# A change to a kernel

A Trainium2 kernel in raw Bass. Each change is traced through the code before it is run; then its result is given, and at the end why.

## The inputs

From the reference program:

~~~python
kernel_name = 'mk_macaron_d2_jaxref_r8_13ceb9'
~~~

The reference program's inputs, by name, type and shape:

~~~text
L0_attn_x: float32 [8, 256, 128]
L0_attn_w_qkv: float32 [384, 128]
L0_attn_b_qkv: float32 [384]
L0_attn_w_lepe: float32 [128, 1, 3]
L0_attn_b_lepe: float32 [128]
L0_ffn_router_w: float32 [64, 128]
L0_ffn_w_gate: float32 [64, 128, 96]
L0_ffn_w_up: float32 [64, 128, 96]
L0_ffn_w_down: float32 [64, 96, 128]
L0_ffn_ws_gate_up: float32 [128, 192]
L0_ffn_ws_down: float32 [96, 128]
L1_attn_Wq: float32 [128, 1024]
L1_attn_bq: float32 [1024]
L1_attn_Wk: float32 [128, 1024]
L1_attn_Wv: float32 [128, 1024]
L1_attn_Wproj: float32 [1024, 128]
L1_attn_bproj: float32 [128]
L1_attn_Wr: float32 [128, 160]
L1_attn_br: float32 [160]
L1_attn_b_nd: float32 [10, 128]
L1_ffn_Wg: float32 [128, 8]
L1_ffn_bg: float32 [8]
L1_ffn_W1: float32 [8, 128, 512]
L1_ffn_b1: float32 [8, 512]
L1_ffn_W2: float32 [8, 512, 128]
L1_ffn_b2: float32 [8, 128]
~~~

## The kernel

This version passes the check below. Parts that the changes do not touch are left out, as marked.

~~~python
from contextlib import ExitStack
import numpy as np
import concourse.bass as bass
from concourse import mybir
F32 = mybir.dt.float32
BF16 = mybir.dt.bfloat16
F16 = mybir.dt.float16
I32 = mybir.dt.int32
F32R = mybir.dt.float32r
ALU = mybir.AluOpType
ACT = mybir.ActivationFunctionType
AX = mybir.AxisListType
ds = bass.ds
P = 128
BATCH = 8
SEQ = 256
TOKENS = BATCH * SEQ
TILES = TOKENS // P
BLOCK = 512
EPS = 1e-5
E0, TOP0, F0, CAPACITY = 64, 8, 96, 64
# ... lines 22 to 29 left out
    def __init__(self, sem, start=0):
        self.sem, self.n = sem, start
# ... lines 32 to 35 left out
class Core:
    def __init__(self, nc, ctx):
        self.nc, self.ctx, self.sem_ctx = nc, ctx, ctx
        self.stage_sems = []
        self.indirect_sems = [ctx.enter_context(nc.semaphore(f"indirect{i}")) for i in range(12)]
# ... lines 41 to 43 left out
    def sem(self, name):
        s = self.sem_ctx.enter_context(self.nc.semaphore(name))
        self.stage_sems.append(s)
        return s
    def indirect(self, totals):
        own = [(self.indirect_sems[i], self.indirect_counts[i]) for i in range(len(totals))]
# ... lines 50 to 54 left out
class Front:
    K, ROW, REGION = 2, 132, TOKENS
# ... lines 57 to 61 left out
    PASSES = 2 * TOKENS // P + E1 - 1
    TILES_OUT = E1 * TOKENS // P + E1 - 1
    def __init__(self, core, name, ctx, w, fills):
        nc = core.nc
        sb = lambda n, s, d=F32: ctx.enter_context(nc.sbuf_tensor(f"{name}_{n}", s, d))
        sem = lambda n: core.sem(f"{name}_{n}")
        K, group = self.K, self.group
        self.core, self.w, self.fills = core, w, fills
# ... lines 70 to 84 left out
        self.repl = sb("repl", [P, group, 2 * E1])
# ... lines 86 to 105 left out
        self.numbered = sem("numbered")
# ... lines 107 to 117 left out
    def tiles(self, g):
        return slice(self.group * g, self.group * g + self.group)
    def fill(self, pool):
        pool.memset(self.logit[:, :, E1:2 * E1], self.ABSENT).then_inc(self.absent_filled, 1)
        pool.iota(self.offset[:, :], [[self.REGION, E1]], base=0, channel_multiplier=0,
                  allow_small_or_imprecise_dtypes=True).then_inc(self.offset_filled, 1)
    def number(self, pool, g):
        K, G = self.K, self.group
        rows = self.rows[:, g, :, :, :]
        pool.iota(rows[:, :, :, P:P + 1].rearrange("p k t n -> p k (t n)").bitcast(I32), [[1, K], [K, G]],
                  base=K * G * g, channel_multiplier=K * TILES).then_inc(self.numbered, 1)
        pool.memset(rows[:, :, :, P + 1:self.ROW], 0.0).then_inc(self.numbered, 1)
    def scatter(self, pool, g):
        for k in range(self.K):
            for t in range(self.group):
                at = self.slot[:, k, self.group * g + t:self.group * g + t + 1]
# ... lines 134 to 137 left out
    def turn(self, pe, g, out):
        pe.wait_ge(self.xn_ready, self.group * (g + 1))
        for t in range(self.group):
            last = pe.transpose(out[:, P * t:P * t + P], self.rows[:, g, 0, t, 0:P], self.core.ident[:, :])
        return last
# ... lines 143 to 150 left out
        G, core = self.group, self.core
# ... lines 152 to 165 left out
    def route(self, dve, step, g, ps):
        K, G, tiles = self.K, self.group, self.tiles(g)
# ... lines 168 to 181 left out
        dve.sem_inc(self.sel_ready, 1)
    def count(self, dve, step, g):
# ... lines 184 to 191 left out
        dve.sem_inc(self.run_ready, 1)
    def places(self, dve, step, g, ps):
        G, tiles = self.group, self.tiles(g)
# ... lines 195 to 199 left out
        dve.tensor_copy(self.slot[:, :, tiles], self.where[:, :, tiles]).then_inc(self.slots_ready, 1)
# ... lines 201 to 215 left out
    def root(self, dve, step, h):
# ... lines 217 to 224 left out
        if h:
            step(dve.scalar_tensor_tensor(self.shift[:, half], self.mean_var[:, half, 0], -1.0, rstd, ALU.mult, ALU.mult))
            dve.sem_inc(self.root_ready, 1)
# ... lines 228 to 231 left out
    def normalise_by_shift(self, act, g):
        act.wait_ge(self.root_ready, 1)
        for n in range(TILES)[self.tiles(g)]:
            act.activation(self.rows[:, g, 0, n % self.group, 0:P], self.core.x[:, n, :], ACT.Identity,
                           bias=self.shift[:, n:n + 1], scale=self.rstd[:, n:n + 1]).then_inc(self.xn_ready, 1)
    def double(self, act, g):
        act.wait_ge(self.xn_ready, self.group * (g + 1))
        act.activation(self.rows[:, g, 1, :, 0:P], self.rows[:, g, 0, :, 0:P], ACT.Copy).then_inc(self.rows_doubled, 1)
class Early:
# ... lines 241 to 243 left out
    def __init__(self, core):
        nc = core.nc
        self.core = core
        self.loaded = core.sem("early_loaded")
        self.zeroed = core.sem("early_zeroed")
        self.w_high = core.sem("early_high")
# ... lines 250 to 255 left out
        sb = lambda n, s, d=F32: ctx.enter_context(self.core.nc.sbuf_tensor(f"early_{n}", s, d))
# ... lines 257 to 266 left out
        sb = lambda n, s: ctx.enter_context(self.core.nc.sbuf_tensor(f"early_raw_{n}", s, F32))
# ... lines 268 to 309 left out
    def scalar(self, act):
        act.wait_ge(self.loaded, self.LOADS * 16)
        act.wait_ge(self.zeroed, 4)
        for raw, parts in self.cuts:
            high_part(lambda out, in_: act.activation(out, in_, ACT.Copy), parts[0], raw).then_inc(self.w_high, 1)
    def rest(self, eng, i):
        raw, parts = self.cuts[i]
        if not i:
            eng.wait_ge(self.loaded, self.LOADS * 16)
            eng.tensor_scalar(self.bq[:, 1, :], self.bq[:, 0, :], -float(D1) ** -0.5, None, ALU.mult).then_inc(self.prepared, 1)
        eng.wait_ge(self.w_high, i + 1)
        rest_part(eng, parts[1], raw, parts[0]).then_inc(self.w_rest, 1)
class Fills:
# ... lines 323 to 330 left out
    def gpsimd(self, pool):
        pool.memset(self.empty[:, :, 0:P], 0.0).then_inc(self.empty_filled, 1)
        pool.iota(self.empty[:, :, P:Front.ROW].bitcast(I32), [[0, self.ROWS], [0, Front.ROW - P]], base=Front.NOWHERE,
                  channel_multiplier=0).then_inc(self.empty_filled, 1)
# ... lines 335 to 347 left out
    sem, before = sent
    eng.wait_ge(sem, before + n)
def bcast(ap, n):
    return ap.unsqueeze(len(ap.shape)).to_broadcast(list(ap.shape) + [n])
def constants(core):
    nc, ctx = core.nc, core.ctx
    core.x = ctx.enter_context(nc.sbuf_tensor("x", [P, TILES, P], F32))
    core.ident = ctx.enter_context(nc.sbuf_tensor("ident", [P, P], F32))
    core.identb = ctx.enter_context(nc.sbuf_tensor("identb", [P, P], BF16))
    core.tri = ctx.enter_context(nc.sbuf_tensor("tri", [P, P], BF16))
    core.before = ctx.enter_context(nc.sbuf_tensor("before", [P, P], BF16))
    core.ones = ctx.enter_context(nc.sbuf_tensor("ones", [P, P], BF16))
    core.psum = ctx.enter_context(nc.psum_tensor("psum", [P, 8, 512], F32))
    core.bank = [core.psum[:, i, :] for i in range(8)]
    core.const_filled = core.sem("const_filled")
    core.const_ready = core.sem("const_ready")
    def pool(eng):
        eng.memset(core.ident[:, :], 0.0).then_inc(core.const_filled, 1)
        eng.memset(core.identb[:, :], 0.0).then_inc(core.const_filled, 1)
# ... lines 367 to 370 left out
        for m in (core.ident, core.identb):
            eng.affine_select(out=m[:, :], in_=m[:, :], compare_op=ALU.not_equal, fill=1.0,
                              base=0, pattern=[[-1, P]], channel_multiplier=1).then_inc(core.const_ready, 1)
        for m, compare in ((core.tri, ALU.is_ge), (core.before, ALU.is_gt)):
            eng.affine_select(out=m[:, :], in_=m[:, :], compare_op=compare, fill=0.0,
                              base=0, pattern=[[1, P]], channel_multiplier=-1).then_inc(core.const_ready, 1)
    return pool
class LayerNorm:
    def __init__(self, core, ctx, name, xn=None, padded=False):
        nc = core.nc
        self.core, self.padded = core, padded
        sb = lambda n, s, d=F32: ctx.enter_context(nc.sbuf_tensor(f"{name}_{n}", s, d))
# ... lines 383 to 404 left out
        def step(ins):
            dve.wait_ge(c.sem, c.on(ins))
# ... lines 407 to 436 left out
    def take_quarter(self, act, q):
        act.wait_ge(self.turned, q + 1)
        if self.padded:
            act.activation(self.xnT[:, 2 * q:2 * q + 2, 1:SEQ + 1], self.ps[q].rearrange("p (b n) -> p b n", n=SEQ),
                           ACT.Copy).then_inc(self.xnT_ready, 1)
        else:
            act.activation(self.xnT[:, 512 * q:512 * q + 512], self.ps[q][:, :], ACT.Copy).then_inc(self.xnT_ready, 1)
# ... lines 444 to 461 left out
def mixture_one(core, name, ctx, w):
    nc = core.nc
    sb = lambda n, s, d=F32: ctx.enter_context(nc.sbuf_tensor(f"{name}_{n}", s, d))
    bank = core.bank
    K = Front.K
    SLOTS = P
    PASSES, ROW = Front.PASSES, Front.ROW
    FIRST = -(-(K * TOKENS // 2 - E1 * (SLOTS - 1)) // SLOTS)
# ... lines 470 to 492 left out
    ex = sb("ex", [P, TILES, E1])
    total = sb("total", [P, TILES])
    den = sb("den", [P, TILES])
# ... lines 496 to 503 left out
    hT = sb("hT", [P, 2, FC1, SLOTS])
# ... lines 505 to 508 left out
    sem = lambda n: core.sem(f"{name}_{n}")
# ... lines 510 to 534 left out
    def sync(sp):
# ... lines 536 to 547 left out
        def read(first, end, numbers):
            for g, (a, b) in enumerate(GROUPS):
                for i in range(max(a, first), min(b, end)):
                    at = numbers[i - first] if i - first < len(numbers) else number(i)
                    sp.dma_start(xin[:, i:i + 1, :], regions[:, ds(at, 1), :]).then_inc(x_loaded[g], 16)
# ... lines 553 to 560 left out
        for s in range(YBUF):
            wait_sent(sp, y_sent[s], 16 * len(range(s, PASSES, YBUF)))
# ... lines 563 to 569 left out
    def gpsimd(pool):
# ... lines 571 to 576 left out
        pool.iota(fill[:, :], [[SLOTS, FULL]], base=0, channel_multiplier=0,
                  allow_small_or_imprecise_dtypes=True).then_inc(lower_ready, 1)
        pool.iota(tile_number[:, :], [[1, PASSES]], base=0, channel_multiplier=0,
                  allow_small_or_imprecise_dtypes=True).then_inc(lower_ready, 1)
        pool.memset(taken[:, E1:E1 + 1], 0.0).then_inc(lower_ready, 1)
        pool.wait_ge(lower_filled, 1)
        pool.affine_select(out=lower[:, :, :], in_=lower[:, :, :], compare_op=ALU.is_gt, fill=0.0,
                           base=0, pattern=[[1, E1], [-1, E1]], channel_multiplier=0).then_inc(lower_ready, 1)
        fr.fills.wait(pool)
        pool.wait_ge(fr.numbered, 2 * fr.groups)
# ... lines 587 to 596 left out
    def tensor(pe):
        def turned(g):
            fr.turn(pe, g, bank[g]).then_inc(fr.turned, 1)
# ... lines 600 to 603 left out
        def count(half):
# ... lines 605 to 625 left out
        def turn(i):
            g = next(g for g, (_, end) in enumerate(GROUPS) if i < end)
            pe.wait_ge(x_loaded[g], 16 * (GROUPS[g][1] - GROUPS[g][0]))
            if i >= 2:
                pe.wait_ge(xT_ready, i - 1)
            else:
                pe.wait_ge(fr.slots_ready, 3 + i)
            pe.transpose(bank[6 + i % 2][:, 0:P], xin[:, i, 0:P], core.ident[:, :]).then_inc(x_turned, 1)
# ... lines 634 to 664 left out
    def scalar(act):
        def take(g):
# ... lines 667 to 669 left out
            act.activation(fr.xnT[:, :], bank[g], ACT.Copy).then_inc(fr.xnT_ready, 1)
# ... lines 671 to 683 left out
        act.activation(ex[:, :, :], ex[:, :, :], ACT.Exp).then_inc(exp_done, 1)
# ... lines 685 to 692 left out
        for q in (2, 3):
            act.wait_ge(back_loaded[q], 16)
            for k in range(K):
                for t in range(4 * q, 4 * q + 4):
                    act.activation(back[:, t, k, :], back[:, t, k, :], ACT.Copy,
                                   scale=weight[:, k, t:t + 1]).then_inc(back_scaled, 1)
    def vector(dve):
        c_ = Chain(chain)
        def step(ins):
            dve.wait_ge(c_.sem, c_.on(ins))
# ... lines 703 to 712 left out
        def places_in_list(first, n):
            own = slice(first, first + n)
# ... lines 715 to 734 left out
        def other_tiles():
            n, own = PASSES - FIRST, slice(FIRST, PASSES)
# ... lines 737 to 746 left out
            dve.tensor_copy(tile_expert[:, own], tile_sum[0:1, own]).then_inc(experts_ready, 1)
# ... lines 748 to 759 left out
        def take_weights(i):
# ... lines 761 to 763 left out
            dve.tensor_copy(wt[i % WBUF][:, :], w_all[:, ds(e, 1), :].rearrange("p a n -> p (a n)")).then_inc(copied, 1)
# ... lines 765 to 780 left out
        dve.tensor_tensor(ex[:, :, :], fr.logit[:, :, 0:E1], bcast(fr.most[:, :], E1), ALU.subtract).then_inc(shifted, 1)
# ... lines 782 to 813 left out
        dve.sem_inc(weight_ready, 1)
        for q in range(2):
# ... lines 816 to 821 left out
            dve.sem_inc(x_final, 1)
        for q in (2, 3):
# ... lines 824 to 827 left out
            dve.sem_inc(x_final, 1)
    return dict(sync=sync, gpsimd=gpsimd, tensor=tensor, scalar=scalar, vector=vector)
def mixture_zero(core, name, ctx, w):
    nc = core.nc
    sb = lambda n, s, d=F32: ctx.enter_context(nc.sbuf_tensor(f"{name}_{n}", s, d))
    ln = LayerNorm(core, ctx, name)
    bank = core.bank
    PAIRS = E0 // 2
    WP = 4
    WE = 4
    WSLOTS = 10
    QUADS = E0 // WE
    CE = BLOCK // CAPACITY
    CHUNKS = E0 // CE
# ... lines 842 to 847 stand in the diff
    number_loaded = sb("number_loaded", [P, CAPACITY])
    number = sb("number", [P, 2, CAPACITY, WP], BF16)
    wgu = [sb(f"wgu{i}", [P, WE, 2 * F0]) for i in range(WSLOTS)]
    wd = [sb(f"wd{i}", [F0, WE, P]) for i in range(WSLOTS)]
    RAISED_X, RAISED_W = 4096.0, 32768.0
    REPLACED = -3.0e38
    ex = sb("ex", [P, TILES, E0])
    repl = sb("repl", [P, TILES, E0])
    mask_all = sb("mask", [P, 1 + TILES, E0], BF16)
    two_all = sb("two", [P, 2 + TILES, E0], BF16)
    four = sb("four", [P, TILES, E0], BF16)
    mask = mask_all[:, 1:1 + TILES, :]
    two = two_all[:, 2:2 + TILES, :]
    place = sb("place", [P, TILES + 1, E0], BF16)
    top = sb("top", [P, TILES, TOP0])
    over = sb("over", [P, TILES, TOP0])
# ... lines 864 to 889 stand in the diff
    logits_done = sem("logits_done")
    topped = sem("topped")
    over_ready = sem("over_ready")
# ... lines 893 to 896 left out
    w_high = sem("w_high")
    w_cut = sem("w_cut")
# ... lines 899 to 905 left out
    sh_h = sem("sh_h")
    sh_y = sem("sh_y")
# ... lines 908 to 918 left out
    hT_ready = sem("hT_ready")
    y_done = sem("y_done")
    ys_ready = sem("ys_ready")
# ... lines 922 to 931 stand in the diff
    def turned_bank(q):
        return bank[5 + q % 2][0:F0, 0:2 * P]
    def ys_group(g):
# ... lines 935 to 940 stand in the diff
        return chunk.rearrange("p (n j) -> p j n", j=WP)[:, j, :]
    def sync(sp):
        sp.dma_start(wr[:, :], w["router"]).then_inc(loaded, 16)
        sp.dma_start(wsgu[:, :], w["ws_gate_up"]).then_inc(loaded, 16)
        sp.dma_start(wsd[:, :], w["ws_down"]).then_inc(loaded, 16)
# ... lines 946 to 951 left out
            sp.dma_start(wd[s][:, :, :], w["down"][:, WE * q:WE * q + WE, :]).then_inc(w_loaded[s], 16)
    def gpsimd(pool):
        pool.memset(zeros[:, :], 0.0).then_inc(filled, 1)
# ... lines 955 to 964 stand in the diff
            pe.wait_ge(ln.xnT_ready, q + 1)
            for i in range(4 * q, 4 * q + 4):
                last = pe.matmul(bank[4 + i // 8][:, E0 * (i % 8):E0 * (i % 8) + E0], ln.xnT[:, P * i:P * i + P],
# ... lines 968 to 974 left out
        def shared(q):
            gate, up = shared_banks[q]
            xq = ln.xnT[:, BLOCK * q:BLOCK * q + BLOCK]
            pe.matmul(gate[0:F0, :], wsgu[:, 0:F0], xq, start=True, stop=True)
            pe.matmul(up[0:F0, :], wsgu[:, F0:2 * F0], xq, start=True, stop=True).then_inc(sh_gu, 1)
        shared(0)
        shared(1)
        pe.wait_ge(filled, 4)
        pe.wait_ge(mask_ready, 1)
        for h in range(2):
# ... lines 985 to 987 left out
            for back in range(1, end, 4):
                begin = max(first, back)
                last = pe.matmul(bank[6 + h][:, E0 * (begin - first):], core.ones[:, :],
# ... lines 991 to 1002 left out
        pe.wait_ge(sh_h, 2)
        for k in range(HALF):
            clear(chunk_bank[k])
        pe.wait_ge(sh_h, 3)
# ... lines 1007 to 1014 stand in the diff
                pe.wait_ge(sh_h, 4)
                for k in range(HALF, 2 * HALF):
                    if k == 2 * HALF - 1:
                        pe.wait_ge(xt_ready, 1)
                    clear(chunk_bank[k])
            with pe.Fori(0, n) as t:
                for k in range(HALF):
                    pe.wait_ge(s_made[half], t * HALF + (k + 1))
                    for i in range(2):
                        pe.matmul(chunk_bank[half * HALF + k], xpart[:, i, ds(t, 1), :].rearrange("p t n -> p (t n)"), S16[:, k, :],
# ... lines 1025 to 1032 stand in the diff
                close(chunk_bank[half * HALF + k]).then_inc(gathered, 1)
        close(bank[4]).then_inc(gathered, 1)
        def gate_up(q):
            s = q % WSLOTS
# ... lines 1037 to 1040 left out
            for j in range(2):
                for i in range(2):
                    at = P * (2 * q + j) + CAPACITY * i
                    last = pe.matmul(gate_up_bank(q)[CAPACITY * i:CAPACITY * i + CAPACITY, j, :],
                                     XT[:, at:at + CAPACITY], wgu[s][:, 2 * j + i, :], start=True, stop=True)
            last.then_inc(gu_done, 1)
        def turn_hidden(q):
# ... lines 1048 to 1052 left out
            for j in range(2):
                last = pe.transpose(turned_bank(q)[:, P * j:P * j + P], hidden[:, q % 2, j, :], core.ident[:, :])
            last.then_inc(h_turned, 1)
        def down(q):
# ... lines 1057 to 1063 left out
            for j in range(2):
                for i in range(2):
                    at = P * (2 * (q % 2) + j)
                    last = pe.matmul(y_bank(g)[CAPACITY * i:CAPACITY * i + CAPACITY, at:at + P],
                                     hiddenT[:, q % 2, P * j + CAPACITY * i:P * j + CAPACITY * i + CAPACITY],
                                     wd[q % WSLOTS][:, 2 * j + i, :], start=True, stop=True)
            last.then_inc(y_done, 1)
        def shared_out(q):
            pe.wait_ge(xt_ready, HALF + 3)
# ... lines 1073 to 1079 stand in the diff
                gate_up(q)
            if 1 <= q < QUADS + 1:
                turn_hidden(q - 1)
            if q >= 2:
                down(q - 2)
# ... lines 1085 to 1119 stand in the diff
        ln.deviation(act)
        for q in range(4):
            act.wait_ge(ln.xn_ready, 4 * (q + 1))
            act.activation(xpart[:, 0, 4 * q:4 * q + 4, :], ln.xn[:, 4 * q:4 * q + 4, :], ACT.Copy,
                           scale=RAISED_X).then_inc(x_high, 1)
            ln.take_quarter(act, q)
        for h in range(2):
            tiles = slice(8 * h, 8 * h + 8)
            act.wait_ge(topped, h + 1)
            for t in range(8):
                last = act.activation(ex[:, 8 * h + t, :], bank[4 + h][:, E0 * t:E0 * t + E0], ACT.Exp,
# ... lines 1131 to 1144 stand in the diff
                           chunk_bank[k].rearrange("p (n j) -> p n j", j=WP), ACT.Copy,
                           scale=1.0 / RAISED_X).then_inc(xt_ready, 1)
        for k in range(HALF + 2):
            take_chunk(k)
        def round_outputs(g):
            act.wait_ge(ys_ready, g + 1)
            p = slice(WP * g, WP * g + WP)
            high_part(copy, ypart[:, p, 0, :], ys_group(g)).then_inc(y_rounded, 1)
        for q in range(QUADS):
# ... lines 1154 to 1156 left out
            act.activation(gate[:, q % 2, :, :], gate_up_bank(q)[:, :, 0:F0], ACT.Silu).then_inc(silu_done, 1)
            if q < 2:
                take_chunk(HALF + 2 + q)
            if q >= 4 and q % 2 == 0:
# ... lines 1161 to 1171 stand in the diff
        def step(ins):
            dve.wait_ge(c.sem, c.on(ins))
        dve.wait_ge(loaded, 64)
        for e in range(2):
            last = dve.tensor_copy(number[:, e, :, :], bcast(number_loaded[:, :], WP))
# ... lines 1177 to 1183 stand in the diff
            dve.scalar_tensor_tensor(xq, bank[7].rearrange("p (t n) -> p t n", n=P), 0.5, xq,
                                     ALU.mult, ALU.add).then_inc(sh_added, 1)
        for q in range(4):
            dve.wait_ge(x_high, q + 1)
            tiles = slice(4 * q, 4 * q + 4)
            dve.scalar_tensor_tensor(xpart[:, 1, tiles, :], ln.xn[:, tiles, :], RAISED_X, xpart[:, 0, tiles, :],
                                     ALU.mult, ALU.subtract).then_inc(x_cut, 1)
# ... lines 1191 to 1197 stand in the diff
            dve.wait_ge(logits_done, 2 * h + 2)
            lg = bank[4 + h].rearrange("p (t e) -> p t e", e=E0)
            for t in range(8):
                last = dve.max(top[:, 8 * h + t, :], lg[:, t, :])
            step(last)
            dve.tensor_scalar(most[:, tiles], top[:, tiles, 0], -1.0, None, ALU.mult)
            for t in range(8):
                last = dve.match_replace(repl[:, 8 * h + t, :], top[:, 8 * h + t, :], lg[:, t, :], REPLACED)
            step(last)
            dve.sem_inc(topped, 1)
            step(dve.tensor_scalar(mask[:, tiles, :], repl[:, tiles, :], 0.5 * REPLACED, None, ALU.is_lt))
        dve.wait_ge(filled, 4)
        step(dve.tensor_tensor(two, mask, mask_all[:, 0:TILES, :], ALU.add))
        step(dve.tensor_tensor(four[:, :, :], two, two_all[:, 0:TILES, :], ALU.add))
        dve.sem_inc(mask_ready, 1)
        dve.tensor_tensor(over[:, :, :], top[:, :, :], bcast(most[:, :], TOP0), ALU.add).then_inc(over_ready, 1)
        cut_weights(0)
        dve.wait_ge(counted, 1)
        for h in range(2):
            ranks = bank[6 + h].rearrange("p (t e) -> p t e", e=E0)
            tiles = slice(8 * h, 8 * h + 8)
            in_pairs = lambda ap: ap.rearrange("p t (k j e) -> p (t k) e j", j=WP, e=2)
            for e in range(2):
                dve.scalar_tensor_tensor(place[:, tiles, :].rearrange("p t (k e j) -> p (t k) e j", j=WP, e=2)[:, :, e, :],
                                         in_pairs(ranks)[:, :, e, :], 1.0,
                                         in_pairs(mask[:, tiles, :])[:, :, e, :], ALU.add, ALU.mult)
# ... lines 1224 to 1236 stand in the diff
                                     here.unsqueeze(2).to_broadcast([P, 2, CAPACITY, WP]),
                                     number[:, :, :, :], ALU.is_equal)
        for half in range(2):
            if half:
                dve.wait_ge(gathered, HALF)
            with dve.Fori(0, n) as t:
                for k in range(HALF):
# ... lines 1244 to 1251 stand in the diff
        step(last)
        dve.sem_inc(wslot_ready, 1)
        dve.wait_ge(over_done, 1)
        step(dve.tensor_reduce(den[:, :], over[:, :, :], AX.X, ALU.add))
        step(dve.reciprocal(den[:, :], den[:, :]))
        step(dve.tensor_scalar(den[:, :], den[:, :], 0.5, None, ALU.mult))
        def take_hidden(q):
# ... lines 1259 to 1261 left out
            dve.tensor_tensor(hidden[:, q % 2, :, :], gate[:, q % 2, :, :], gate_up_bank(q)[:, :, F0:2 * F0],
# ... lines 1263 to 1268 left out
        def take_outputs(g):
            dve.wait_ge(y_done, 2 * g + 2)
            p = slice(WP * g, WP * g + WP)
            if g >= YRING:
# ... lines 1273 to 1278 stand in the diff
            if q >= 1:
                take_turned(q - 1)
            if q >= 4 and q % 2 == 0:
# ... lines 1282 to 1304 stand in the diff
VW = 32
def attention_zero(core, name, ctx, w):
    nc = core.nc
    sb = lambda n, s, d=F32: ctx.enter_context(nc.sbuf_tensor(f"{name}_{n}", s, d))
    sem = lambda n: core.sem(f"{name}_{n}")
    ln = LayerNorm(core, ctx, name, padded=True)
    bank = core.bank
    SCALE = float(1.0 / np.sqrt(D0))
    HW = 32
    PARTS = 3 * D0
    STEPS = H0 // 2
# ... lines 1316 to 1354 left out
    filled = sem("filled")
# ... lines 1356 to 1388 left out
    FIRST, END = -3 * STEPS - 1, BATCH * STEPS + 4
# ... lines 1390 to 1416 left out
    def rope(eng, b, step):
        s = b % 2
        src = elu[s][:, :, :].rearrange("p t (h d) -> p t h d", d=D0)
        turn = rot[s][:, :, :].rearrange("p t (h d) -> p t h d", d=D0)
# ... lines 1421 to 1427 left out
    def stacks(eng, b, step):
# ... lines 1429 to 1436 left out
        for a, m in enumerate((q, k)):
            full = z[s][:, 2 * a:2 * a + 2, :].rearrange("p t (h d) -> p (t h) d", d=D0)
            at = 2 * D0 if a == 0 else D0
            last = rest_part(eng, m[:, :, at:at + D0], full, m[:, :, 0:D0])
        return last
    def gpsimd(pool):
        c = Chain(pool_chain)
        def step(ins):
            pool.wait_ge(c.sem, c.on(ins))
# ... lines 1446 to 1453 left out
        pool.memset(ln.xnT[:, :, 0:SEQ + 2:SEQ + 1], 0.0).then_inc(filled, 1)
        for m in stack:
            pool.memset(m[:, :, :, :, PARTS:HW].rearrange("p a t h d -> p (a t h) d"), 0.0).then_inc(filled, 1)
        step(pool.memset(head[:, :], 0.0))
        for part in range(2):
            ins = pool.affine_select(out=head[:, :].rearrange("p (g j) -> p g j", j=HG),
                                     in_=head[:, :].rearrange("p (g j) -> p g j", j=HG), compare_op=ALU.not_equal,
                                     fill=1.0, base=-H0 * part, pattern=[[-HG, GROUPS], [-HW - 1, HG]],
                                     channel_multiplier=1)
# ... lines 1463 to 1474 left out
        for i, last in ((0, 0), (1, P - 1)):
            pool.memset(edge[:, i, last:last + 1], 1.0).then_inc(filled, 1)
        for m in Vs:
            pool.memset(m[:, :, :, D0 + 1:VW].rearrange("p t h d -> p (t h) d"), 0.0).then_inc(filled, 1)
            pool.memset(m[:, :, :, D0:D0 + 1].rearrange("p t h d -> p (t h) d"), 1.0).then_inc(filled, 1)
# ... lines 1480 to 1500 left out
    def tensor(pe):
# ... lines 1502 to 1505 left out
        def project(b):
# ... lines 1507 to 1509 left out
            if b == 0:
                pe.wait_ge(loaded, 3 * 16)
                pe.wait_ge(filled, 1)
# ... lines 1513 to 1521 left out
        def turn_stack(b, v):
# ... lines 1523 to 1526 left out
            if b == 0 and v == 0:
                pe.wait_ge(filled, 3)
# ... lines 1529 to 1537 left out
        def values_and_convolution(b):
            i = value_bank(b)
            claim(i)
            if b == 0:
                pe.wait_ge(v_prep_ready, 1)
                pe.wait_ge(filled, 5)
            pe.wait_ge(ln.xnT_ready, b // 2 + 1)
            out = bank[i].rearrange("p (a t n) -> p a t n", a=2, t=2)
            for t in range(2):
                at = 1 + P * t
# ... lines 1548 to 1599 left out
        def values(m):
# ... lines 1601 to 1604 left out
            if m == 0:
                pe.wait_ge(filled, 11)
# ... lines 1607 to 1653 left out
    def scalar(act):
        def copy(out, in_):
            return act.activation(out, in_, ACT.Copy)
        def exponentials(b):
# ... lines 1658 to 1662 left out
            act.activation(flat, bank[i], ACT.Relu, scale=-1.0).then_inc(neg_ready, 1)
            act.wait_ge(neg_ready, b + 1)
            act.activation(flat, flat, ACT.Exp, scale=-1.0).then_inc(exp_ready, 1)
# ... lines 1666 to 1679 left out
        def probabilities(b, u):
# ... lines 1681 to 1684 left out
            act.activation(PT[m % 4][:, :, :, :].rearrange("p j t n -> p j (t n)"),
                           core.psum[:, 2 + 2 * (u % 2):4 + 2 * (u % 2), :], ACT.Exp, scale=SCALE).then_inc(p_ready, 1)
# ... lines 1687 to 1689 left out
        copy(select[:, :, :], bcast(head[:, :], P)).then_inc(select_ready, 1)
        ln.take_quarter(act, 0)
        for n in range(FIRST, END):
            i, u = place(n)
            if n == FIRST + 1:
                ln.take_quarter(act, 1)
                act.wait_ge(rows_done, 1)
                copy(lepe_rows[:, :, :].rearrange("p j n -> p (j n)"), bank[VB]).then_inc(rows_ready, 1)
# ... lines 1698 to 1707 left out
    def vector(dve):
        ln.vector(dve)
        c = Chain(chain)
        def step(ins):
            dve.wait_ge(c.sem, c.on(ins))
# ... lines 1713 to 1756 left out
        def finish(m):
# ... lines 1758 to 1764 left out
            dve.tensor_tensor(attn[:, :, :, :], o[:, :, :, 0:D0], bcast(rden[:, :, :], D0), ALU.mult).then_inc(o_read, 1)
# ... lines 1766 to 1792 left out
def attention_one(core, name, ctx, w):
    nc = core.nc
    sb = lambda n, s, d=F32: ctx.enter_context(nc.sbuf_tensor(f"{name}_{n}", s, d))
    ln = LayerNorm(core, ctx, name)
    bank = core.bank
# ... lines 1798 to 1807 left out
    G = sb("G", [P, 2, H1, SPAN])
# ... lines 1809 to 1813 left out
    SLOTS = 4
# ... lines 1815 to 1819 left out
    sums = sb("sums", [P, SLOTS, 2])
# ... lines 1821 to 1842 left out
    STEPS = ([("R", 0), ("QK", 0)], [("G", 0), ("G", 1), ("QK", 1)], [("G", 2), ("G", 3), ("QK", 2)],
             [("G", 4), ("G", 5), ("QK", 3)], [("G", 6), ("G", 7), ("QK", 4)],
             [("QK", 5), ("V", 0)], [("QK", 6), ("V", 1), ("V", 2)], [("QK", 7), ("V", 3)])
    FIRST = ([("R", 0)] + [("G", j) for j in range(4)] + [("QK", 0), ("QK", 1)] + [("G", j) for j in range(4, 8)]
# ... lines 1847 to 1855 left out
    def at(b, kind):
        return pieces[b, kind]
    def wait_piece(eng, b, *kind):
        _, i, n = at(b, kind)
        eng.wait_ge(piece_read[i], n + 1)
    def by_act(kind):
        which, j = kind
# ... lines 1863 to 1884 left out
    def gpsimd(pool):
        pool.memset(RT[:, :, :], 0.0).then_inc(zeroed, 1)
        def split(b):
            if b >= 2:
                pool.wait_ge(piece_done, at(b - 1, ("R", 0))[0])
# ... lines 1890 to 1920 left out
    def tensor(pe):
        ln.turn_quarter(pe, 0)
        early.wait_split(pe)
        def piece(b, kind):
            which, j = kind
            s = b % 2
            _, i, used = at(b, kind)
# ... lines 1928 to 1953 left out
        def tables(b, u):
            pair = [k for k in STEPS[u] if k[0] == "G"]
# ... lines 1956 to 1978 left out
        def turn(b, c):
            for i in range(2):
                n = b * H1 + 2 * c + i
                pe.wait_ge(pn_ready, n + 1)
                if n >= 2:
                    pe.wait_ge(pT_ready, n - 1)
                for j in range(3):
                    last = pe.transpose(bank[2 + i][:, P * j:P * j + P], pr[:, n % SLOTS, P * j:P * j + P],
                                        core.ident[:, :])
                last.then_inc(p_turned, 1)
# ... lines 1989 to 2036 left out
    def store_piece(eng, is_act, b, kind):
        which, j = kind
        s = b % 2
        g, i, _ = at(b, kind)
        out = bank[PIECE_BANKS[i]]
        copy = (lambda dst, src: eng.activation(dst, src, ACT.Copy)) if is_act else eng.tensor_copy
# ... lines 2043 to 2067 left out
    def scalar(act):
        ln.deviation(act)
        ln.take_quarter(act, 0)
        def probabilities(n):
# ... lines 2072 to 2077 left out
            act.activation(pr[:, o, P:3 * P], L[:, o, P:3 * P], ACT.Exp, bias=least[:, o, 1:2], scale=-1.0,
                           accum_out=sums[:, o, 1:2]).then_inc(p_ready, 1)
# ... lines 2080 to 2107 left out
    def vector(dve):
        ln.statistics(dve)
        ln.normalise(dve, 0)
        def logits(b, h):
# ... lines 2112 to 2118 left out
            S = bank[h % 2]
# ... lines 2120 to 2131 left out
        def add(b):
            dve.wait_ge(out_done, b + 1)
            dve.wait_ge(x_biased, b + 1)
            xb = core.x[:, 2 * b:2 * b + 2, :]
            dve.tensor_tensor(xb, xb, bank[7][:, 0:SEQ].rearrange("p (t n) -> p t n", n=P), ALU.add).then_inc(out_added, 1)
# ... lines 2137 to 2151 left out
def build(nc, w, out, stages):
    with ExitStack() as ctx:
        core = Core(nc, ctx)
        core.out_rows = out.rearrange("(t p) d -> p t d", p=P)
# ... lines 2156 to 2158 left out
        core.fills = {name: OneFill(fills, i) for i, name in enumerate(("f1", "g1"))}
        core.early = Early(core)
# ... lines 2161 to 2183 left out
        def _(sp):
# ... lines 2185 to 2197 left out
        def _(pool):
# ... lines 2199 to 2227 left out
    step = np.exp(np.arange(0, D0, 2, dtype=np.float32) * np.float32(-np.log(10000.0) / D0))
# ... lines 2229 to 2264 left out
~~~

## The check

Each version is built for the chip and then run in the instruction-level simulator with its race detector on. The run must end, and the outputs must be finite and agree with the reference within bounds. A version can fail by a data race, a semaphore race, a deadlock, NaN or inf, wrong values, a read of memory that it has not written, or a refusal by the build. The simulator fills memory that was never written with NaN and refuses most reads of bytes that still belong to an earlier tile. The race detector takes semaphore waits and drains, with what follows from them, as order. Queue order serves between TensorE's matmuls and transposes, except in the row-tile case below; on another engine it does not order a compute instruction's write after an earlier compute instruction's read, whatever the distance. It also counts as data races, when nothing orders them, two engines on one PSUM bank and 32-partition quadrant, reads included; two matmuls from different row tiles of one tiling mode into one bank and quadrant; and two Pool instructions in which different Q7 cores both read or both write the same 16 partitions, the cores being counted from each operand's start partition. A wait on an engine's compute instruction covers its earlier compute instructions. Most reads of SBUF or PSUM bytes last written under another tensor's name are refused, padding included.

## Change 1, to the kernel above

~~~diff
--- before.py
+++ after.py
@@ -842,6 +842,7 @@
     HALF = CHUNKS // 2
     RING = 4
     SHARED_AT = (3, 6, 9, 12)
+    MADE_AT = (10, 11, 13, 14)
     wr = sb("wr", [P, E0])
     wsgu = sb("wsgu", [P, 2 * F0])
     wsd = sb("wsd", [F0, P])
@@ -864,26 +865,34 @@
     most = sb("most", [P, TILES])
     den = sb("den", [P, TILES])
     room = sb("room", [1, 2, TILES])
-    count_f = sb("count_f", [1, 1])
-    count = sb("count", [1, 1], I32)
+    count_f = sb("count_f", [1, 2])
+    count = sb("count", [1, 2], I32)
     zeros = sb("zeros", [P, BLOCK], BF16)
     xpart = sb("xpart", [P, 2, TILES, P], F16)
-    wpart = sb("wpart", [P, TILES, E0, 2], F16)
+    wpart = sb("wpart", [P, TILES, PAIRS, 6], F16)
+    WIDTH = 5
+    halves_of = lambda tiles, i: wpart[:, tiles, :, 0:4].rearrange("p t q (e i) -> p (t q) e i", i=2)[:, :, :, i]
+    in_pair = lambda ap: ap.rearrange("p t (q e) -> p (t q) e", e=2)
+    token = sb("token", [P, TILES])
+    PASS = 8
+    PASSES = TILES // PASS
+    own_token = sb("own_token", [P, PASSES + 1, PAIRS])
     S16 = sb("S", [P, RING, BLOCK], F16)
     S = S16[:, :, :].bitcast(BF16)
     XT = sb("XT", [P, E0 * CAPACITY])
     act_s = XT[0:F0, HALF * BLOCK:2 * HALF * BLOCK].rearrange("p (q n) -> p q n", n=BLOCK)
     wboth = sb("wboth", [P, PAIRS, 2])
     wslot = sb("wslot", [P, PAIRS])
-    hT = sb("hT", [F0, 4, BLOCK])
+    tables = [repl[:, :, :].rearrange("p t e -> p (t e)"), ex[:, :, :].rearrange("p t e -> p (t e)")]
+    hT = [tables[q // 2][0:F0, BLOCK * (q % 2):BLOCK * (q % 2) + BLOCK] for q in range(4)]
+    pass_token, sums = tables
     gate = sb("gate", [P, 2, 2, F0])
     hidden = sb("hidden", [P, 2, 2, F0])
     hiddenT = sb("hiddenT", [F0, 2, 2 * P])
     YRING = 2
     ys = sb("ys", [P, YRING * WP, P])
     ypart = sb("ypart", [P, PAIRS, 2, P])
-    ST = sb("ST", [P, RING, BLOCK])
-    summed = sb("summed", [P, P])
+    ST = sb("ST", [P, RING, PASS * P])
     sem = lambda n: core.sem(f"{name}_{n}")
     loaded = sem("loaded")
     filled = sem("filled")
@@ -922,10 +931,11 @@
     y_rounded = sem("y_rounded")
     y_cut = sem("y_cut")
     c_made = sem("c_made")
-    c_turned = sem("c_turned")
-    st_ready = sem("st_ready")
+    numbered = sem("numbered")
     combined = sem("combined")
-    sum_read = sem("sum_read")
+    first_summed = sem("first_summed")
+    sums_ready = sem("sums_ready")
+    sums_turned = sem("sums_turned")
     x_added = sem("x_added")
     def gate_up_bank(q):
         return bank[1 + q % 2][:, 0:4 * F0].rearrange("p (j n) -> p j n", n=2 * F0)
@@ -935,6 +945,8 @@
         return ys[:, WP * (g % YRING):WP * (g % YRING) + WP, :]
     def y_bank(g):
         return bank[3 + g % 2]
+    sum_bank = [bank[6], bank[7]]
+    BACK = [(0, slice(0, 4)), (3, slice(4, 6)), (4, slice(6, 8))]
     chunk_bank = [bank[i] for i in (0, 1, 2, 3, 5, 6, 7, 0)]
     shared_banks = [(bank[i], bank[i + 1]) for i in (0, 2, 4, 6)]
     def pair(chunk, j):
@@ -955,10 +967,18 @@
         pool.memset(place[:, TILES, :], 0.0).then_inc(filled, 1)
         pool.memset(mask_all[:, 0:1, :], 0.0).then_inc(filled, 1)
         pool.memset(two_all[:, 0:2, :], 0.0).then_inc(filled, 1)
+        pool.iota(token[:, :], [[P, TILES]], base=1, channel_multiplier=1,
+                  allow_small_or_imprecise_dtypes=True).then_inc(filled, 1)
+        pool.wait_ge(filled, 5)
+        pool.tensor_copy(wpart[:, :, :, 4], bcast(token[:, :], PAIRS)).then_inc(filled, 1)
         for g in range(PAIRS // WP):
             pool.wait_ge(y_rounded, g + 1)
             p = slice(WP * g, WP * g + WP)
             rest_part(pool, ypart[:, p, 1, :], ys_group(g), ypart[:, p, 0, :]).then_inc(y_cut, 1)
+            if g == 1:
+                pool.wait_ge(sh_y, 2)
+                pool.iota(pass_token, [[1, PASS * P]], base=1, channel_multiplier=0,
+                          allow_small_or_imprecise_dtypes=True).then_inc(numbered, 1)
     def tensor(pe):
         pe.wait_ge(loaded, 64)
         def logits(q):
@@ -1007,8 +1027,10 @@
         clear(bank[4])
         pe.wait_ge(x_cut, 4)
         pe.wait_ge(w_cut, 2)
+        pe.wait_ge(filled, 6)
         pe.wait_ge(count_ready, 1)
         n = pe.value_load(count[0:1, 0:1], min_val=1, max_val=TILES)
+        passes = pe.value_load(count[0:1, 1:2], min_val=1, max_val=PASSES)
         for half in range(2):
             pe.sem_inc(s_used[half], RING)
             if half:
@@ -1025,8 +1047,8 @@
                                   start=False, stop=False, skip_group_check=True)
                     for j in range(WP):
                         p = (half * HALF + k) * WP + j
-                        rhs = wpart[:, ds(t, 1), 2 * p:2 * p + 2, :].rearrange("p t e i -> p (t e i)")
-                        last = pe.matmul(bank[4][:, 4 * p:4 * p + 4], pair(S16[:, k, :], j), rhs,
+                        rhs = wpart[:, ds(t, 1), p, 0:WIDTH].rearrange("p t i -> p (t i)")
+                        last = pe.matmul(bank[4][:, WIDTH * p:WIDTH * p + WIDTH], pair(S16[:, k, :], j), rhs,
                                          start=False, stop=False, skip_group_check=True)
                     last.then_inc(s_used[half], 1)
             for k in range(HALF):
@@ -1073,7 +1095,7 @@
             if q:
                 pe.wait_ge(sh_added, q)
             for t in range(4):
-                last = pe.matmul(bank[7][:, P * t:P * t + P], hT[:, q, P * t:P * t + P], wsd[:, :], start=True, stop=True)
+                last = pe.matmul(bank[7][:, P * t:P * t + P], hT[q][:, P * t:P * t + P], wsd[:, :], start=True, stop=True)
             last.then_inc(sh_y, 1)
         for q in range(QUADS + 2):
             if q < QUADS:
@@ -1085,35 +1107,30 @@
             if q in SHARED_AT:
                 shared_out(SHARED_AT.index(q))
         pe.wait_ge(ys_ready, PAIRS // WP)
-        pe.sem_inc(combined, RING)
-        pe.sem_inc(sum_read, 1)
-        pe.sem_inc(c_turned, RING)
-        pe.sem_inc(st_ready, RING)
-        with pe.Fori(0, n) as t:
-            def turn(k):
-                pe.wait_ge(c_made, t * CHUNKS + (k + 1))
-                pe.wait_ge(st_ready, t * CHUNKS + (k + 1))
-                for j in range(WP):
-                    last = pe.transpose(bank[k % RING].bitcast(BF16)[:, P * j:P * j + P],
-                                        pair(S[:, k % RING, :], j), core.identb[:, :])
-                last.then_inc(c_turned, 1)
-            def combine(k):
-                pe.wait_ge(st_ready, t * CHUNKS + (k + RING + 1))
-                pe.wait_ge(y_cut, k + 1)
-                if k == 0:
-                    pe.wait_ge(sum_read, t + 1)
-                for j in range(WP):
-                    p = k * WP + j
-                    last = pe.matmul(bank[6][:, 0:2 * P], ST[:, k % RING, P * j:P * j + P].bitcast(F32R),
-                                     ypart[:, p, :, :].rearrange("p i n -> p (i n)").bitcast(F32R),
-                                     start=(p == 0), stop=(p == PAIRS - 1))
-                last.then_inc(combined, 1)
-            turn(0)
-            turn(1)
-            for k in range(CHUNKS):
-                if k + 2 < CHUNKS:
-                    turn(k + 2)
-                combine(k)
+        pe.sem_inc(x_added, PASS)
+        with pe.Fori(0, passes) as t:
+            def add(p, g):
+                for i in range(2):
+                    last = pe.matmul(sum_bank[g], ypart[:, p, i, :].bitcast(F32R),
+                                     ST[:, p % RING, BLOCK * g:BLOCK * g + BLOCK].bitcast(F32R),
+                                     start=(p == 0 and i == 0), stop=(p == PAIRS - 1 and i == 1))
+                return last
+            for p in range(PAIRS):
+                pe.wait_ge(y_cut, p // WP + 1)
+                pe.wait_ge(c_made, t * PAIRS + (p + 1))
+                last = add(p, 0)
+                if p < PAIRS - RING:
+                    add(p, 1).then_inc(combined, 1)
+            last.then_inc(first_summed, 1)
+            for p in range(PAIRS - RING, PAIRS):
+                add(p, 1).then_inc(combined, 1)
+            pe.wait_ge(x_added, t * PASS + PASS)
+            for i, (b, tiles) in enumerate(BACK):
+                pe.wait_ge(sums_ready, t * len(BACK) + (i + 1))
+                for k in range(tiles.start, tiles.stop):
+                    at = P * (k - tiles.start)
+                    last = pe.transpose(bank[b][:, at:at + P], sums[:, P * k:P * k + P], core.ident[:, :])
+                last.then_inc(sums_turned, 1)
     def scalar(act):
         def copy(out, in_):
             return act.activation(out, in_, ACT.Copy)
@@ -1131,14 +1148,14 @@
                                       bias=most[:, 8 * h + t:8 * h + t + 1])
             last.then_inc(exp_done, 1)
             act.wait_ge(exp_done, h + 1)
-            act.activation(wpart[:, tiles, :, 0], ex[:, tiles, :], ACT.Copy, scale=RAISED_W).then_inc(w_high, 1)
+            act.activation(halves_of(tiles, 0), in_pair(ex[:, tiles, :]), ACT.Copy, scale=RAISED_W).then_inc(w_high, 1)
         act.wait_ge(over_ready, 1)
         act.activation(over[:, :, :], over[:, :, :], ACT.Exp).then_inc(over_done, 1)
         for q in range(4):
             act.wait_ge(sh_gu, q + 1)
             act.activation(act_s[:, q, :], shared_banks[q][0][0:F0, :], ACT.Silu).then_inc(sh_silu, 1)
         act.wait_ge(count_ready, 1)
-        n = act.value_load(count[0:1, 0:1], min_val=1, max_val=TILES)
+        passes = act.value_load(count[0:1, 1:2], min_val=1, max_val=PASSES)
         def take_chunk(k):
             act.wait_ge(gathered, k + 1)
             act.activation(XT[:, BLOCK * k:BLOCK * k + BLOCK].rearrange("p (j n) -> p n j", j=WP),
@@ -1161,11 +1178,15 @@
                 round_outputs(q // 2 - 2)
         round_outputs(PAIRS // WP - 2)
         round_outputs(PAIRS // WP - 1)
-        with act.Fori(0, n) as t:
-            for k in range(CHUNKS):
-                act.wait_ge(c_turned, t * CHUNKS + (k + RING + 1))
-                act.wait_ge(combined, t * CHUNKS + (k + 1))
-                copy(ST[:, k % RING, :].bitcast(F32R), bank[k % RING].bitcast(BF16)[:, 0:BLOCK]).then_inc(st_ready, 1)
+        with act.Fori(0, passes) as t:
+            for i, (_, tiles) in enumerate(BACK):
+                if i == 0:
+                    act.wait_ge(first_summed, t + 1)
+                else:
+                    act.wait_ge(combined, t * PAIRS + PAIRS)
+                own = slice(P * tiles.start, P * tiles.stop)
+                g = tiles.start // 4
+                copy(sums[:, own], sum_bank[g][:, own.start - BLOCK * g:own.stop - BLOCK * g]).then_inc(sums_ready, 1)
     def vector(dve):
         ln.vector(dve)
         c = Chain(chain)
@@ -1177,7 +1198,7 @@
         step(last)
         def shared_hidden(q):
             dve.wait_ge(sh_silu, q + 1)
-            dve.tensor_tensor(hT[:, q, :], act_s[:, q, :], shared_banks[q][1][0:F0, :], ALU.mult).then_inc(sh_h, 1)
+            dve.tensor_tensor(hT[q], act_s[:, q, :], shared_banks[q][1][0:F0, :], ALU.mult).then_inc(sh_h, 1)
         def shared_add(q):
             dve.wait_ge(sh_y, q + 1)
             xq = core.x[:, 4 * q:4 * q + 4, :]
@@ -1191,7 +1212,7 @@
         def cut_weights(h):
             tiles = slice(8 * h, 8 * h + 8)
             dve.wait_ge(w_high, h + 1)
-            dve.scalar_tensor_tensor(wpart[:, tiles, :, 1], ex[:, tiles, :], RAISED_W, wpart[:, tiles, :, 0],
+            dve.scalar_tensor_tensor(halves_of(tiles, 1), in_pair(ex[:, tiles, :]), RAISED_W, halves_of(tiles, 0),
                                      ALU.mult, ALU.subtract).then_inc(w_cut, 1)
         for h in range(2):
             tiles = slice(8 * h, 8 * h + 8)
@@ -1224,13 +1245,16 @@
             step(dve.tensor_reduce(room[:, 0, tiles], ranks[0:1, :, :], AX.X, ALU.min))
         dve.sem_inc(ranks_read, 1)
         step(dve.tensor_scalar(room[:, 1, :], room[:, 0, :], float(CAPACITY), None, ALU.is_lt))
-        step(dve.tensor_reduce(count_f[:, :], room[:, 1, :], AX.X, ALU.add))
+        dve.tensor_reduce(count_f[:, 0:1], room[:, 1, :], AX.X, ALU.add)
+        step(dve.tensor_reduce(count_f[:, 1:2], room[:, 1, :].rearrange("p (t i) -> p t i", i=PASS)[:, :, 0], AX.X,
+                               ALU.add))
         step(dve.tensor_copy(count[:, :], count_f[:, :]))
         dve.sem_inc(count_ready, 1)
         cut_weights(1)
         for q in range(4):
             shared_hidden(q)
         n = dve.value_load(count[0:1, 0:1], min_val=1, max_val=TILES)
+        passes = dve.value_load(count[0:1, 1:2], min_val=1, max_val=PASSES)
         def make_chunk(t, k, out):
             here = place[:, ds(t, 1), CE * k:CE * k + CE].rearrange("p t (e j) -> p (t e) j", j=WP)
             return dve.tensor_tensor(out.rearrange("p (e n j) -> p e n j", e=2, j=WP),
@@ -1244,8 +1268,10 @@
                     dve.wait_ge(s_used[half], t * HALF + (k + 1))
                     make_chunk(t, half * HALF + k, S16[:, k, :]).then_inc(s_made[half], 1)
         dve.wait_ge(gathered, 2 * HALF + 1)
-        step(dve.tensor_reduce(wboth[:, :, :], bank[4][:, 0:4 * PAIRS].rearrange("p (q e i) -> p q e i", e=2, i=2),
-                               AX.X, ALU.add))
+        of_slot = bank[4][:, 0:WIDTH * PAIRS].rearrange("p (q w) -> p q w", w=WIDTH)
+        for t in range(PASSES + 1):
+            dve.tensor_scalar(own_token[:, t, :], of_slot[:, :, 4], float(-P * PASS * t), None, ALU.add)
+        step(dve.tensor_reduce(wboth[:, :, :], of_slot[:, :, 0:4].rearrange("p q (e i) -> p q e i", i=2), AX.X, ALU.add))
         for i in range(2):
             own = slice(CAPACITY * i, CAPACITY * i + CAPACITY)
             last = dve.tensor_scalar(wslot[own, :], wboth[own, :, i], 1.0 / RAISED_W, None, ALU.mult)
@@ -1273,6 +1299,9 @@
                 dve.wait_ge(y_cut, g - YRING + 1)
             dve.tensor_tensor(ys_group(g), y_bank(g).rearrange("p (q n) -> p q n", n=P), bcast(wslot[:, p], P),
                               ALU.mult).then_inc(ys_ready, 1)
+        def make_block(t, p):
+            return dve.tensor_scalar(ST[:, p % RING, :].bitcast(F32R), pass_token, own_token[:, t, p:p + 1], None,
+                                     ALU.is_equal).then_inc(c_made, 1)
         for q in range(QUADS + 1):
             if q < QUADS:
                 take_hidden(q)
@@ -1282,23 +1311,26 @@
                 take_outputs(q // 2 - 2)
             if q - 1 in SHARED_AT:
                 shared_add(SHARED_AT.index(q - 1))
+            if q in MADE_AT:
+                dve.wait_ge(numbered, 1)
+                make_block(0, MADE_AT.index(q))
         take_outputs(PAIRS // WP - 1)
         dve.wait_ge(sh_added, 4)
-        dve.wait_ge(c_turned, RING)
-        for k in range(RING):
-            make_chunk(0, k, S[:, k, :]).then_inc(c_made, 1)
-        with dve.Fori(0, n) as t:
-            for k in range(RING, CHUNKS + RING):
-                dve.wait_ge(c_turned, t * CHUNKS + (k + 1))
-                ahead = k // CHUNKS
-                make_chunk(t + ahead, k % CHUNKS, S[:, k % RING, :]).then_inc(c_made, 1)
-            dve.wait_ge(combined, t * CHUNKS + (CHUNKS + RING))
-            dve.tensor_reduce(summed[:, :], bank[6][:, 0:2 * P].rearrange("p (i n) -> p n i", i=2), AX.X,
-                              ALU.add).then_inc(sum_read, 1)
-            dve.wait_ge(sum_read, t + 2)
-            xt = core.x[:, ds(t, 1), :].rearrange("p t n -> p (t n)")
-            dve.scalar_tensor_tensor(xt, summed[:, :], den[:, ds(t, 1)], xt, ALU.mult, ALU.add).then_inc(x_added, 1)
-            dve.wait_ge(x_added, t + 1)
+        with dve.Fori(0, passes) as t:
+            for p in range(RING, PAIRS + RING):
+                dve.wait_ge(combined, t * PAIRS + (p - RING + 1))
+                ahead = p // PAIRS
+                dve.tensor_scalar(ST[:, p % RING, :].bitcast(F32R), pass_token,
+                                  own_token[:, ds(t + ahead, 1), p % PAIRS], None, ALU.is_equal).then_inc(c_made, 1)
+            for i, (b, tiles) in enumerate(BACK):
+                dve.wait_ge(sums_turned, t * len(BACK) + (i + 1))
+                for k in range(tiles.start, tiles.stop):
+                    at = P * (k - tiles.start)
+                    xt = core.x[:, :, :].rearrange("p (t i) n -> p t i n", i=PASS)[:, ds(t, 1), k, :]
+                    dve.scalar_tensor_tensor(xt.rearrange("p t n -> p (t n)"), bank[b][:, at:at + P],
+                                             den[:, :].rearrange("p (t i) -> p t i", i=PASS)[:, ds(t, 1), k],
+                                             xt.rearrange("p t n -> p (t n)"), ALU.mult, ALU.add).then_inc(x_added, 1)
+            dve.wait_ge(x_added, t * PASS + 2 * PASS)
     return dict(sync=sync, gpsimd=gpsimd, tensor=tensor, scalar=scalar, vector=vector)
 H0, D0 = 16, 8
 HG = 4
~~~

### Trace

1. The hunks, in order.
   - 842: adds the constant `MADE_AT`.
   - 864: `count`/`count_f` go to two columns. `wpart` becomes [P,16,32,6]. `token` and `own_token` are new. `hT` stops being a buffer and becomes views of `repl` (q 0,1) and `ex` (q 2,3). `pass_token` is `repl` and `sums` is `ex`. `ST` grows to [P,4,1024] and `summed` goes.
   - 922, 935: semaphores `numbered`, `first_summed`, `sums_ready`, `sums_turned` arrive; `c_turned`, `st_ready`, `sum_read` leave. `sum_bank` is banks 6 and 7; `BACK` uses banks 0, 3, 4.
   - 955: Pool iota and copy of token numbers (`filled` 5, 6), and an iota into `pass_token`.
   - 1007, 1025, 1073, 1085: PE waits, 5-wide weight matmuls, `hT[q]`, and a new combine loop over passes.
   - 1131, 1161: ACT writes `halves_of` and copies the sums.
   - 1177 to 1282: DVE uses `hT[q]`, the new counts, `own_token`, `make_block`, and the new add loop.

2. Space. `wpart` goes from 4096 to 6144 bytes, `token` adds 64, `own_token` adds 3*32*4 = 384, `ST` goes from 8192 to 16384. `hT` (8192) and `summed` (512) go. The net is about +2 KiB. The whole total cannot be formed, and the growth is small.

3. Do the `filled` counts hold? Four memsets gave 4. The token iota makes 5, Pool waits for 5, and the copy makes 6. PE waits for 6 before its first read of `wpart[..., 4]`. DVE's wait for 4 still covers the earlier memsets, since Pool issues the later increments after them. Tokens run from 1 to 2048, which fp16 holds exactly. Column 4 is disjoint from columns 0:4, which ACT and DVE write. Column 5 is never read, because `0:WIDTH` stops at 5.

4. Counts. `room[:,1,:]` viewed as (2, 8) at i=0 gives tiles 0 and 8, so `passes` is 1 or 2. The first reduce has no `step`, but the `step` on the second covers it before the copy. `own_token` has 3 rows, so `t + ahead` reaches at most 2, in bounds. An empty slot has token 0, which never equals 1..1024; row 1 gives -1024. The `step` on the `wboth` reduce covers the `own_token` writes before any block reads them.

5. Bank 4 uses 5*32 = 160 columns, inside 512, and the final `close(bank[4])` still precedes `gathered` 9. Each rhs is [128,5] fp16, like the other fp16 operands. Those operands close.

6. Combine loop, first pass. DVE makes blocks 0..3 at q = 10, 11, 13, 14, so `c_made` reaches 4. PE at p=0 waits `y_cut` 1 and `c_made` 1. Block 4 needs `combined` 1, which is `add(0, 1)`. At p = 27, `combined` is 28, so blocks up to 31 can be made. The last four g=0 adds then run, `first_summed` rises, and the four g=1 adds take `combined` to 32. DVE at p = 35 waits for 32 and makes block 3 of the next pass. `c_made` is then 36 and pass 1 needs 33 to start. No cycle appears.

7. Could `add(0, 1)` hit bank 7 while `shared_add(3)` reads it? `shared_add(3)` is issued at q=13. PE first passes `pe.wait_ge(ys_ready, PAIRS // WP)`, whose eighth increment is the `take_outputs` after the loop, later on DVE. That wait covers the earlier DVE reads, those of banks 3 to 6 included.

8. End of pass. ACT copies bank 6 after `first_summed`, while PE writes only bank 7, and copies bank 7 after `combined` 32. PE waits `sums_ready` 1, 2, 3 before its transposes, so pass 1 starts after all copies. `x_added` begins at 8: PE's wait is for 8 in pass 0 and 16 in pass 1. DVE's eight adds take it to 16, which its last wait asks for. Banks 0, 3 and 4 are therefore rewritten only after DVE has read them.

9. Shared bytes of `repl`. The mask `tensor_scalar` that reads `repl` sits in `step`, so DVE waits on it before writing `hT[0]` and `hT[1]`. Pool's iota over `repl` waits `sh_y` 2, after PE has read both halves. DVE waits `numbered` 1 before the first block. That table closes.

10. Shared bytes of `ex`. `hT[2]` is `ex[0:96]`, flat columns 0..511, which are tiles 0..7; `hT[3]` is columns 512..1023, tiles 8..15. The readers of `ex` are ACT's `w_high` activations and DVE's `cut_weights`. ACT's reads finish before DVE passes `dve.wait_ge(w_high, h + 1)`. `cut_weights(0)` reads tiles 0..7 and is followed by waits on later DVE instructions, `step(dve.tensor_reduce(room...` among them. Those cover it, so `hT[2]` is safe.

11. Is `cut_weights(1)` covered before `hT[3]` is written? The DVE order is `cut_weights(1)`, then `for q in range(4): shared_hidden(q)`. The first reads `in_pair(ex[:, 8:16, :])` and increments `w_cut`. `shared_hidden(3)` runs `dve.wait_ge(sh_silu, q + 1)` with 4 and writes `hT[3]`, the same bytes on partitions 0..95. There is no `step` and no wait on `w_cut` or `sh_h` in between on DVE.

12. Could `sh_silu` 4 carry the order? It comes from ACT's Silu after `sh_gu` 4, from PE's `shared(3)`. ACT waits only `sh_gu` there. On PE, `wait_ge(w_cut, 2)` and the printed `sh_h` waits stand after the left-out lines 991 to 1002. All lines from `pe.wait_ge(sh_h, 2)` to the gather loop are printed and contain no `shared` call, so `shared(2)` and `shared(3)` stand in that left-out part. `shared(3)` writes banks 6 and 7, whose earlier readers are the rank reads. Those are covered by `ranks_read`, which is incremented before `cut_weights(1)`. Nothing in the printed code makes `sh_gu` 4 depend on `w_cut` 2 or on any `sh_h`.

13. Does DVE's own queue serve instead? The check says that, off TensorE, queue order does not order a compute instruction's write after an earlier compute instruction's read, whatever the distance. The Trainium skill's VectorE page likewise says that its pipeline flush is not a data-visibility fence. So the `ex` read by `cut_weights(1)` and the write of `hT[3]` are unordered. Before the change `hT` was its own buffer, so no such pair existed.

14. Later uses of `ex` as `sums`: ACT writes it after `first_summed`, which PE raises after `shared_out(3)` has read `hT[3]`. Pass 1's rewrite waits `first_summed` 2, after pass 0's transposes. These close.

15. The values, counts and banks traced come out consistent. The one open pair is the DVE read of `ex` tiles 8..15 by `cut_weights(1)` against the DVE write of `hT[3]`. It does not depend on the data and is met before the combine loop. Only an unseen wait on `sh_h` or `w_cut` ahead of `shared(3)` would close it, and the banks give no cause for one. The forecast is a data race on `ex`.

Verdict before the run: it fails with a data race (chance of passing: 17 in 100).

### Result

The version failed with a data race.

~~~text
RaceCondition: Single-core race (core 0)
WRITE(f0_ex) without proper synchronization with prior op READ(f0_ex) which is DVE instruction #111, but this WRITE is only synchronized with DVE instructions through #110.
Prior Instruction I-13422 : DVE TensorScalarPtr wait:S[f0_w_high]>=2 out=[dt.float16@f0_wpart_set+1537:[[3072, 128], [6, 256], [2, 2]]] in=[dt.float32@f0_ex_set+512:[[1024, 128], [1, 512]], 32768, dt.float16@f0_wpart_set+1536:[[3072, 128], [6, 256], [2, 2]]] op0=AluOpType.mult reverse0=False op1=AluOpType.subtract reverse1=False apply_transpose=False is_tensor_scalar_addr=False is_scalar_tensor_tensor=True is_tensor_tensor_scan=False negate_second_output=False  update:S[f0_w_cut]++1
Current Instruction I-13430 : DVE TensorTensor wait:S[f0_sh_silu]>=4 out=[dt.float32@f0_ex_set+512:[[1024, 96], [1, 512]]] in=[dt.float32@f0_XT_set+3584:[[4096, 96], [1, 512]], dt.float32@psum_set+3584:[[4096, 96], [1, 512]]] op=AluOpType.mult  update:S[f0_sh_h]++1
~~~

## Trying a fix

Step 11 found it: the prior read is `cut_weights(1)` on `ex` from column 512, DVE #111, raising `w_cut`; the unordered write is `hT[3]` on 96 partitions behind `sh_silu` 4. A repair can have DVE wait for `w_cut` 2 in between.

~~~diff
--- before.py
+++ after.py
@@ -1252,4 +1252,5 @@
         dve.sem_inc(count_ready, 1)
         cut_weights(1)
+        dve.wait_ge(w_cut, 2)
         for q in range(4):
             shared_hidden(q)
~~~

The wait is met only when both `cut_weights` instructions have completed, so DVE instruction #111 is ordered before every `hT` write. Its increments stand earlier on DVE and need only `w_high` 2, which ACT raises without these later DVE lines, so no cycle arises. No space or count changes. The remaining risk is a fault further on, in the new combine loop or its unprinted surroundings, which the first stop hid; the traced counts and bank handovers there agree. Chance of passing: 85 in 100.

The patched version passed the check.

The pass confirms that waiting for `w_cut` 2 removes the reported race and that the check finds no other fault behind it; the patched version was not run on a chip. The patch cures the fault. Placed before the loop, it also holds back `shared_hidden(0)` and `shared_hidden(1)`, which write `repl`, and `shared_hidden(2)`, which writes the other half of `ex`; none of them needs this order. The same wait just before `shared_hidden(3)` would order the reported pair. No part of the change is lost.

## Why change 1 failed

The deciding rule comes from the check: off TensorE, queue order does not order a compute instruction's write after an earlier compute instruction's read, whatever the distance. Before the change `hT` was its own buffer, so these bytes did not meet.

On a chip harm is unlikely. The Trainium skill's VectorE page measures stale data for a read after a write with no operation between, and says one intervening DVE operation removes it. Here `shared_hidden(0)`, `(1)` and `(2)` stand between, on a strict FIFO queue. The page does not measure a write after a read, and no chip was run.

The trace in hindsight. Steps 11 and 13 decided it: the two accesses with no wait between them, and the rule that DVE's queue does not order them.

Step 12 rests partly on left-out lines: it places `shared(3)` there, and step 15 allows that an unseen wait might order the pair. The message settles that doubt, since the write already carries the wait for `sh_silu` 4 and is still unordered. Step 13 leans on the skill's flush warning, which is measured for a read after a write; the check's own rule carries the point.

The patched version leaves every other line of the change alone, so the traced token, bank and semaphore counts stand under the simulator. Step 10's finding that `hT[2]` is safe fits the message, which names the other half of `ex`.

To carry over. When a buffer becomes a view of an older scratch tensor, list that tensor's last accesses on every engine, the writing engine included, and check that a semaphore wait or a drain, or what follows from them, orders each before the first overwrite. Off TensorE, program order alone does not order a compute instruction's write after an earlier compute instruction's read in this check.
